# A change to a kernel

A Trainium2 kernel in raw Bass. Each change is traced through the code before it is run; then its result is given, and at the end why.

## The inputs

From the reference program:

~~~python
kernel_name = 'mk_seq_postln_d1_jaxref_r8_d91f28'
~~~

The reference program's inputs, by name, type and shape:

~~~text
L0_attn_x: float32 [8, 512, 256]
L0_attn_w_qkv: float32 [256, 768]
L0_attn_w_out: float32 [256, 256]
L0_ffn_gate_w: float32 [16, 256]
L0_ffn_gate_b: float32 [16]
L0_ffn_w1: float32 [16, 176, 256]
L0_ffn_b1: float32 [16, 176]
L0_ffn_w2: float32 [16, 256, 176]
L0_ffn_b2: float32 [16, 256]
L0_ffn_w3: float32 [16, 176, 256]
L0_ffn_b3: float32 [16, 176]
L0_ffn_ws1: float32 [352, 256]
L0_ffn_bs1: float32 [352]
L0_ffn_ws2: float32 [256, 352]
L0_ffn_bs2: float32 [256]
L0_ffn_ws3: float32 [352, 256]
L0_ffn_bs3: float32 [352]
~~~

## The kernel

This version passes the check below. Parts that the changes do not touch are left out, as marked.

~~~python
from contextlib import ExitStack
import numpy as np
import concourse.bass as bass
from concourse import mybir
P = 128
B, S, D = 8, 512, 256
HEADS, HD = 16, 16
E, H, HS, TOP_K = 16, 176, 352, 6
KD = D // P
QT = S // P
GH = 4
NG = HEADS // GH
# ... lines 13 to 18 left out
T_ALL = B * S
PAY = 276
ID_COL = D + E
CAP = T_ALL + P
UNUSED_ROW = E * CAP
PAD_RUNS = 16
BLOCKS = 207
UNROLL = 8
LAST_BLOCKS = BLOCKS % UNROLL
HK = H // 2
UP, W2_AT = 2 * H, 4 * H
W_COLS = W2_AT + 2 * D
W_E = 2 * W_COLS
BIAS_AT, BIAS_K, DOWN_K = 96, 98, 100
ST = 3
# ... lines 34 to 40 stand in the diff
MASKED = -1e30
TAKEN = -3.0e38
TWO_ONES = float(np.array([0x3F803F80], np.uint32).view(np.float32)[0])
# ... lines 44 to 49 left out
assert SF % ST_BANKS == 0
# ... lines 51 to 59 left out
MISC = {
    (0, 0): "m", (0, 1): "q0", (0, 2): "k0", (0, 3): "v0", (0, 4): "v1", (0, 5): "q1", (0, 6): "k1", (0, 7): "t0",
    (1, 1): "t1", (1, 2): "m", (1, 4): "p0", (1, 5): "p1",
    (2, 1): "m", (2, 4): "x0", (2, 5): "x1",
# ... lines 64 to 96 left out
QK = NEXT_BATCH[:4]
BATCH_BEFORE = ("t0", "t1", "p0", "p1", "x0", "x1", "r", "d")
# ... lines 99 to 107 left out
SCATTERS_LAST.update({(1, s): 1 for s in (0, 2, 3, 4, 5)})
SCATTERS_LAST.update({(2, s): 1 for s in (0, 1, 2, 3, 6, 7)})
SCATTERS_LAST.update({(3, 0): 1, (3, 1): 1, (3, 2): 2, (3, 3): 1, (3, 4): 2})
# ... lines 111 to 126 stand in the diff
LATE_W_AT = {3: ((0, 0),), 4: ((0, 1),), 7: ((1, 0),), 8: ((1, 1),), 11: ((2, 0),), 12: ((2, 1),), 15: ((3, 0), (3, 1))}
LATE_LOAD_AT = {5: 0, 8: 1, 12: 2, 15: 3}
# ... lines 129 to 139 stand in the diff
def fills_of(g, s):
    done = sum(FILLS_OF_SUB[g][:s])
    return tuple(range(done, done + FILLS_OF_SUB[g][s]))
# ... lines 143 to 145 left out
    first, last = isinstance(b, int) and b == 0, isinstance(b, int) and b == B - 1
    if first and stage in BATCH_BEFORE:
        return False
    return not (last and (stage in NEXT_BATCH or (stage == "m" and g == NG - 1)))
# ... lines 150 to 162 left out
assert len(MISC) % 2 == 0
def epilogue_fill(stage):
    return fill_of(FILLS_BEFORE_EPILOGUE + EPILOGUE.index(stage) + 1)
def postln_layer(nc, xT, x, wqk, wv, wo, gw, gb, ws, we, b13, b2s, out):
# ... lines 167 to 172 left out
    def sem(name):
        return ctx.enter_context(nc.semaphore(name))
    def sb(name, shape, dt=fp32, where=ctx):
        return where.enter_context(nc.sbuf_tensor(name, shape, dt))
    def sa(name, shape, dt=fp32):
        return sb(name, shape, dt, phase_a)
    with ctx:
# ... lines 180 to 241 left out
        before = sa("before", [P, P], bf16)
# ... lines 243 to 267 left out
        w_raw = [sb(f"w_raw{n}", [P, W_COLS], where=phase_w) for n in range(2)]
# ... lines 269 to 274 left out
        sb("raw_end", [P, 2 * W_COLS - 4 * KD * P * 2 - 2 * H])
        late_raw = sb("late_raw", [P, W_COLS], where=phase_l)
        phase_l.close()
        hidden = [sb(f"hidden{n}", [P, HT_TOK]) for n in range(2)]
        h_hi = [sb(f"h_hi{n}", [P, HT_TOK], f32r) for n in range(2)]
        h_lo = [sb(f"h_lo{n}", [P, HT_TOK], f32r) for n in range(2)]
        X1T = [sb(f"x1T_{n}", [P, 2, KD, HT_TOK], f32r) for n in range(2)]
        w_shared = sb("ws_hi_lo", [P, ST, 2, 6, P], f32r)
        W = [w_shared[:, :, n] for n in range(2)]
        z_sb = [sb(f"z_sb{n}", [P, HALF, D], where=phase_z) for n in range(2)]
        x1T_raw = [sb(f"x1T_raw{n}", [P, KD, HT_TOK], where=phase_z) for n in range(2)]
        phase_z.close()
        y_sb = [sb(f"y_sb{n}", [P, D]) for n in range(4)]
        xb = [sb(f"xb{n}", [P, PAY]) for n in range(4)]
# ... lines 289 to 300 stand in the diff
        st = [psum[:, n, :] for n in range(ST_BANKS)]
        sm = [psum[:, n, :] for n in (2, 4, 5)]
# ... lines 303 to 307 left out
        y_ps = [psum[:, 4 + n, :] for n in range(2)]
        xt_ps = [psum[:, n, :] for n in (2, 6)]
        ht_ps = [psum[:, n, :] for n in (3, 7)]
# ... lines 311 to 360 left out
        passed_pool = sem("passed_pool")
# ... lines 362 to 374 left out
        late_loaded = [sem(f"late_loaded{n}") for n in range(len(x1T_late))]
# ... lines 376 to 378 left out
        h_hi_done = sem("h_hi_done")
        h_lo_done = sem("h_lo_done")
        down_done = sem("down_done")
        z_done = sem("z_done")
        z_stored = [sem(f"z_stored{n}") for n in range(2)]
# ... lines 384 to 396 left out
        y_full = sem("y_full")
        y_out = sem("y_out")
# ... lines 399 to 411 stand in the diff
        LAST = B - 1
        STEPS_R = 11
# ... lines 414 to 419 stand in the diff
        def raw_x1T(hc):
            if hc == HC1 + 1:
                return X1T[hc % 2][:, 1].bitcast(fp32), x1T_loaded[hc % 2], 16 * (hc // 2 + 1)
            if hc < HC1 + 1:
                return x1T_raw[hc % 2], x1T_loaded[hc % 2], 16 * (hc // 2 + 1)
            return x1T_late[hc - HC1 - 2], late_loaded[hc - HC1 - 2], 16
        def rows_of(flat, hc):
            rows = flat[hc * HT_TOK:hc * HT_TOK + HT_TOK]
            if hc == HC1 + 1:
                return rows.rearrange("(q p) d -> p q d", p=P)
            return rows.rearrange("(p q) d -> p q d", q=HALF)
        def in_order(src, dst, hc):
            if hc == HC1 + 1:
                return src[:], dst
            return (src[:].rearrange("p k (t q) -> p k q t", q=HALF), dst.rearrange("p k (q t) -> p k q t", q=HALF))
        def split_x1_of(T):
            if T // ST + 1 == HC1:
                return HC1 if T % ST == 0 else None
            return T // ST + 1 if T % ST == 1 and T // ST + 1 < HALVES else None
        def tokens_of(rows, t):
            return rows[t * S:t * S + S].rearrange("(q p) d -> p q d", p=P)
        def settle(eng, passed):
            eng.sem_inc(passed, 1)
        def moved(j0, k):
            return j0 + (k // UNROLL) * UNROLL, k % UNROLL
        def by_blocks(eng, body):
            for turn in range(LATE_TURNS):
                body(UNROLL * turn, turn == 0, False)
            with eng.Fori(0, BLOCKS // UNROLL - LATE_TURNS) as turn:
                body(UNROLL * turn + LATE_TURNS * UNROLL, False, False)
            body(BLOCKS - LAST_BLOCKS, False, True)
# ... lines 451 to 459 stand in the diff
            sp.dma_start(xT_raw[:], xT[0]).then_inc(xT_loaded, 16)
            sp.dma_start(wv_raw, wv).then_inc(w_loaded, 16)
# ... lines 462 to 464 left out
            def load_stack(nb, par, half):
                stacks = ((stack_q[par], Q_BLOCKS), (stack_k[par], K_BLOCKS))
                for n, part in ((0, 0), (1, 0), (0, 1), (0, 2), (1, 1), (1, 2)):
# ... lines 468 to 470 left out
                    bank, count = fill_of(tile + 1) if nb == 0 else fill_no(nb - 1, key_of(QK[tile]))
                    ready, value = ((misc_free[bank], count), (part_m_done, 4 * nb + tile + 1),
# ... lines 473 to 530 left out
            def load_x1T(hc):
                buf, loaded, _ = raw_x1T(hc)
                sp.wait_ge(x1_stored, STORED * (hc // 2 + 2))
                sp.dma_start(buf[:], x1T_of(hc)).then_inc(loaded, 16)
# ... lines 535 to 544 left out
            def store_pads():
                sp.wait_ge(pads_set, 16)
                sp.wait_ge(pad_rows_done, 1)
                for e in range(0, E, 4):
# ... lines 549 to 551 left out
                    for n, r in enumerate(rows):
                        tiles, pads = TILES_TO_PADS
                        sp.wait_ge(down_done, PADS_FROM + (e + n) * tiles // pads)
# ... lines 555 to 565 left out
            def load_late_w(m):
                if m == 0:
                    sp.wait_ge(down_done, T1)
# ... lines 569 to 571 left out
            def load_blocks(j0, first, last):
# ... lines 573 to 577 left out
                if first:
# ... lines 579 to 581 left out
                    sp.wait_ge(x1T_lo_done, HC1 + 1)
                for k in range(blocks_of(last)):
                    if not (first and k < 4):
                        sp.wait_ge(xt_full, j0 + (k - 3))
                        sp.wait_ge(xb_used, j0 + (k - 3))
# ... lines 587 to 597 stand in the diff
            sp.dma_start(bias[:], b13).then_inc(small_loaded, 16)
            sp.dma_start(b2_rows[:], b2s).then_inc(small_loaded, 16)
            load_stack(0, 0, 0)
# ... lines 601 to 605 left out
            late = T_ALL + P - HC1 * HT_TOK
            sp.dma_start(z_d[HC1 * HT_TOK:T_ALL + P].rearrange("(q p) d -> p q d", p=P),
                         b2_rows[:].unsqueeze(1).to_broadcast([P, late // P, D])).then_inc(z_set, 16)
            sp.dma_start(x1_d[T_ALL:T_ALL + P], b2_rows[:]).then_inc(z_set, 16)
# ... lines 610 to 612 left out
            sp.dma_start(pads_d, pad_block[:]).then_inc(pads_set, 16)
            for b in range(B):
                iteration(b, b % 2)
# ... lines 616 to 624 stand in the diff
                    load_final(i, src, dst)
# ... lines 626 to 633 stand in the diff
            def fill(no, banks=shared):
                bank, count = no
                pe.wait_ge(misc_free[bank], count - 1)
# ... lines 637 to 644 left out
            def scores_for_max(G, par, g, f):
# ... lines 646 to 651 left out
                for i, h in enumerate(heads):
# ... lines 653 to 809 left out
            def epilogue(t):
# ... lines 811 to 815 left out
                for stage in EPILOGUE_AT.get(t, ()):
                    misc_stage(B, 0, stage, fill(epilogue_fill(stage), shared_late), LAST % 2)
            def shared_up(T):
                t, hc, n = T % ST, T // ST, bank_of(T)
# ... lines 820 to 823 left out
                if T in (T1, T1 + 1):
                    pe.wait_ge(hb_done, BLOCKS - 1 + T - T1)
                elif T >= 2:
                    pe.wait_ge(hidden_done, T - 1)
                src = X1T[hc % 2]
                for i in range(2):
                    last = three_pass(uv_ps[n][:, i * HT_TOK:(i + 1) * HT_TOK], lambda a, k: W[a][:, t, 2 * i + k, :],
                                      lambda b, k: src[:, b, k, :])
                last.then_inc(uv_tile_full, 1)
            def shared_down(T):
                t, hc, n = T % ST, T // ST, bank_of(T)
# ... lines 835 to 846 stand in the diff
            def block_tables():
                pe.wait_ge(table_step, TABLE_STEPS)
# ... lines 849 to 853 left out
            def x_rows(j0, k):
                pe.wait_ge(xb_loaded[k % 4], 4 * j0 + 16 * (k // 4 + 1))
                for d in range(KD):
                    last = nc.tensor.transpose(xt_ps[k % 2][:, d * P:d * P + P], xb[k % 4][:, d * P:d * P + P], ident[:])
                last.then_inc(xt_full, 1)
            def block_up(j0, k, at, first):
# ... lines 860 to 862 left out
                else:
                    pe.wait_ge(hidden_done, T1 - 1 + k)
                pe.wait_ge(x_lo_done, j0 + (k + 1))
                nc.tensor.matmul(uv, select[0:BIAS_K, :], w_flat[0:BIAS_K, bass.ds(at + W_COLS + W2_AT, UP)],
# ... lines 867 to 881 left out
            def block_down(j0, k, at, early):
# ... lines 883 to 885 left out
                else:
                    pe.wait_ge(z_done, HC1 - 1 + k)
# ... lines 888 to 896 left out
                last.then_inc(y_full, 1)
            def blocks(j0, first, last):
# ... lines 899 to 905 left out
                count = blocks_of(last)
# ... lines 907 to 939 left out
            end, k = BLOCKS - LAST_BLOCKS, LAST_BLOCKS - 1
# ... lines 941 to 951 left out
        def _(act):
# ... lines 953 to 964 left out
            def split_w(i):
# ... lines 966 to 976 left out
                else:
# ... lines 978 to 980 left out
                    copy(w_all[:, e, 0, W2_AT:W_COLS], w_raw[i % 2][:, W2_AT:W_COLS], row_mask[:, 0:1]).then_inc(
# ... lines 982 to 988 left out
            def misc_stage(b, g, stage, no, misc=None):
# ... lines 990 to 992 left out
                bank, count = no
                act.wait_ge(misc_full[bank], count)
# ... lines 995 to 1075 left out
            for n, stage in enumerate(PROLOGUE[:-1]):
                misc_stage(-1, 0, stage, fill_of(n + 1), PROLOGUE_BANKS[n])
                if n == K_BY_ACT:
                    bank, count = fill_of(n + 1)
                    act.wait_ge(misc_free[bank], count)
# ... lines 1081 to 1095 left out
            def silu(T):
                n = bank_of(T)
                act.wait_ge(uv_tile_full, T + 1)
                if T >= 2:
                    act.wait_ge(h_lo_done, T - 1)
                nc.scalar.activation(hidden[n][:], uv_ps[n][:, 0:HT_TOK], ACT.Silu,
                                     bias=bias[:, 0, T % ST:T % ST + 1]).then_inc(gated_done, 1)
            def high(T):
                act.wait_ge(hidden_done, T + 1)
                if T >= 2:
                    act.wait_ge(down_done, T - 1)
                copy(h_hi[bank_of(T)][:], hidden[bank_of(T)][:]).then_inc(h_hi_done, 1)
            def high_x(j0, k, early):
# ... lines 1109 to 1111 left out
                copy(xb_hi[k % 2][:], xt_ps[k % 2][:, 0:D].rearrange("p (d t) -> p d t", d=KD)).then_inc(x_hi_done, 1)
            def high_h(j0, k, early):
                act.wait_ge(ht_full, j0 + (k + 1))
                if not (early and k < 2):
                    act.wait_ge(y_full, j0 + (k - 1))
                elif k == 0:
                    act.wait_ge(hb_ones, 2)
                copy(hb_hi[k % 2][0:HK], ht_ps[k % 2][0:HK, 0:D].rearrange("p (d t) -> p d t", d=KD)).then_inc(
# ... lines 1120 to 1125 left out
            def weigh(j0, k, early):
                act.wait_ge(y_full, j0 + (k + 1))
                act.wait_ge(combine_done, j0 + (k + 1))
                if not (early and k < 4):
# ... lines 1130 to 1136 stand in the diff
                e = W_ORDER[W_FRONT - ST + m]
                if half == 0:
# ... lines 1139 to 1149 left out
                else:
                    copy(w_all[:, e, 0, W2_AT:W_COLS], late_raw[:, W2_AT:W_COLS], row_mask[:, 0:1]).then_inc(
                        late_w_hi, 1)
            def blocks(j0, first, last):
                for k in range(blocks_of(last)):
# ... lines 1155 to 1158 left out
                    if not (last and k == LAST_BLOCKS - 1):
                        high_x(*moved(j0, k + 1), first)
                    block_silu(j0, k, first)
                    if first and k < 2:
                        store_z(HC1 - 2 + k)
                    if first and k == 2:
                        load_x1T(HC1 + 1)
                    for m, half in LATE_W_AT.get(j0 + k, ()) if isinstance(j0, int) else ():
                        split_late_w(m, half)
# ... lines 1168 to 1174 stand in the diff
            act.wait_ge(small_loaded, 32)
            def load_x1T(hc):
                buf, loaded, _ = raw_x1T(hc)
                act.wait_ge(x1_stored, STORED * (hc // 2 + 2))
                act.wait_ge(x1T_lo_done, hc - 1)
                if hc == HC1 + 1:
                    act.wait_ge(uv_tile_full, T1)
                act.dma_start(buf[:], x1T_of(hc)).then_inc(loaded, 16)
# ... lines 1183 to 1185 left out
            def store_z(hc):
                act.wait_ge(z_done, hc + 1)
                act.dma_start(rows_of(z_d, hc), z_sb[hc % 2][:]).then_inc(z_stored[hc % 2], 16)
# ... lines 1189 to 1192 left out
            for T in range(T1):
                if T == SOFTMAX_TILE:
                    router_softmax(LAST)
                silu(T)
                if T == 0:
                    load_x1T(2)
# ... lines 1199 to 1217 left out
            end, k = BLOCKS - LAST_BLOCKS, LAST_BLOCKS - 1
# ... lines 1219 to 1239 left out
        def _(dve):
            def split_w(i):
                dve.wait_ge(wt_hi, i + 1)
                if i < ST:
                    nc.vector.tensor_tensor(W[1][:, i],
                                            w_raw[i % 2][:, 0:6 * P].rearrange("p (s n) -> p s n", s=6),
                                            W[0][:, i].bitcast(fp32), ALU.subtract).then_inc(wt_lo, 1)
                else:
                    e = W_ORDER[i - ST]
                    nc.vector.tensor_tensor(w_all[:, e, 1, :], w_raw[i % 2][:], w_all[:, e, 0, :].bitcast(fp32),
                                            ALU.subtract).then_inc(wt_lo, 1)
            def low_x1(hc):
# ... lines 1252 to 1254 left out
                low = in_order(src, X1T[hc % 2][:, 1], hc)[1]
                nc.vector.tensor_tensor(low, raw, high, ALU.subtract).then_inc(x1T_lo_done, 1)
# ... lines 1257 to 1277 left out
            def misc_stage(b, tp, stage, no):
                t = b - 1
                if stage[0] == "p":
                    f = int(stage[1])
                    bank, count = no
                    dve.wait_ge(misc_full[bank], count)
# ... lines 1284 to 1287 left out
                    nc.vector.tensor_tensor(x1p[tp][:, 2 * f:2 * f + 2, 0:D],
                                            banks_of(b)[bank].rearrange("p (q d) -> p q d", q=2),
                                            x_res[:, 2 * f:2 * f + 2, :], ALU.add).then_inc(misc_free[bank], 1)
# ... lines 1291 to 1295 left out
            def rest_of(nb, tile, no):
                dve.wait_ge(misc_free[no[0]], no[1])
                nc.vector.tensor_tensor(rest[:, tile % 2, :], rest[:, tile % 2, :],
                                        parts[tile % 2][0][:, tile // 2, :], ALU.subtract).then_inc(rest_done, 1)
            def low_x_of(nb):
                dve.wait_ge(xT_hi_done, nb + 1)
                nc.vector.tensor_tensor(XT[1][:], xT_raw[:], XT[0][:].bitcast(fp32), ALU.subtract).then_inc(
                    xT_lo_done, 1)
            def split_shift(G, gpar, no, step):
                high, mid, low = shift_parts[gpar]
                if step == 0:
                    dve.wait_ge(misc_free[no[0]], no[1])
                    nc.vector.tensor_tensor(shift_rest[:], shift[:], high[:], ALU.subtract).then_inc(shift_step, 1)
# ... lines 1309 to 1311 left out
                else:
                    dve.wait_ge(shift_step, 3 * G + 2)
                    nc.vector.tensor_tensor(low[:], shift_rest[:], mid[:], ALU.subtract).then_inc(shift_step, 1)
# ... lines 1315 to 1318 left out
            def norm_rows(G, g):
# ... lines 1320 to 1322 left out
                nc.vector.tensor_tensor(dst.rearrange("p q (h d) -> p q h d", h=GH), rows[:, :, :, 0:HD],
                                        recip[:].unsqueeze(3).to_broadcast([P, QT, GH, HD]),
                                        ALU.mult).then_inc(rows_used, 1)
            def route(t, tp, no, part):
                base = STEPS_R * t
                if part == 0:
# ... lines 1329 to 1332 left out
                    nc.vector.tensor_tensor(logits[:], rows[:, :, 0:E], logit_lo[:], ALU.add).then_inc(
                        misc_free[no[0]], 1)
                elif part == 1:
# ... lines 1336 to 1338 left out
                    nc.vector.tensor_tensor(logits[:], logits[:], top[:].unsqueeze(2).to_broadcast([P, QT, E]),
                                            ALU.subtract).then_inc(router_step, 1)
                elif part == 2:
# ... lines 1342 to 1346 left out
                    nc.vector.tensor_tensor(gate[:], expo[:], total[:].unsqueeze(2).to_broadcast([P, QT, E]),
                                            ALU.mult).then_inc(router_step, 1)
                elif part == 3:
                    dve.wait_ge(router_step, base + 6)
                    nc.vector.tensor_tensor(biased[:, :, 0:E], gate[:],
                                            gate_b[:].unsqueeze(1).to_broadcast([P, QT, E]),
                                            ALU.add).then_inc(router_step, 1)
# ... lines 1354 to 1358 left out
                else:
# ... lines 1360 to 1368 left out
                    nc.vector.scalar_tensor_tensor(x1p[tp][:, :, D:ID_COL], marked[:, :, 0:E], TAKEN, gate[:],
                                                   ALU.is_equal, ALU.mult).then_inc(router_step, 1)
                    nc.vector.tensor_scalar(chosen[:], marked[:, :, 0:E], TAKEN, None, ALU.is_equal).then_inc(
                        router_step, 1)
            def rank(t, tp, no):
                bank, count = no
                full = banks_of(t + 1)[bank]
                dve.wait_ge(misc_full[bank], count)
                nc.vector.tensor_tensor(place[:], full[:, 0:QT * E].rearrange("p (q e) -> p q e", q=QT),
                                        carry[:].unsqueeze(1).to_broadcast([P, QT, E]), ALU.add).then_inc(rank_step, 1)
                dve.wait_ge(rank_step, RANKED * t + 1)
                nc.vector.tensor_tensor(carry[:], full[:, QT * E:QT * E + E], carry[:], ALU.add).then_inc(
                    misc_free[bank], 1)
                nc.vector.tensor_tensor(place[:], place[:], chosen[:], ALU.mult).then_inc(rank_step, 1)
# ... lines 1383 to 1388 left out
                nc.vector.tensor_scalar(index[tp][:].rearrange("p (q k) -> p q k", q=QT), top_place[:, :, 0:TOP_K],
                                        1.0, None, ALU.subtract).then_inc(index_done, 1)
            def expert_rows(no):
                dve.wait_ge(misc_free[no[0]], no[1])
                nc.vector.tensor_scalar(pad_rows[:], carry[0:1, :], 1.0, None, ALU.subtract).then_inc(pad_rows_done, 1)
# ... lines 1394 to 1398 left out
                nc.vector.tensor_scalar(skip[:], n_blocks[:], -float(P), float(CAP), ALU.mult, ALU.add).then_inc(
                    table_step, 1)
                settle(dve, passed_dve)
                nc.vector.tensor_tensor_scan(last_block[:], scan_ones[:], n_blocks[:], 0.0, ALU.mult,
                                             ALU.add).then_inc(table_step, 1)
            def block_rows():
# ... lines 1405 to 1410 left out
                nc.vector.tensor_tensor(skipped[:], passed_e[:], skip[:].unsqueeze(1).to_broadcast([P, 2, E]),
                                        ALU.mult).then_inc(table_step, 1)
                dve.wait_ge(table_step, 7)
                nc.vector.reduce_sum(skipped_rows[:], skipped[:], AX.X).then_inc(table_step, 1)
                nc.vector.tensor_scalar(of_block[:, 2:4], expert_of[:], float(W_E), None, ALU.mult).then_inc(table_step, 1)
                dve.wait_ge(table_step, 9)
                nc.vector.scalar_tensor_tensor(of_block[:, 0:2], block_no[:], float(P), skipped_rows[:], ALU.mult,
                                               ALU.add).then_inc(table_step, 1)
# ... lines 1419 to 1508 left out
            for n, ((hi, lo), raw, names) in enumerate(
# ... lines 1510 to 1512 left out
                nc.vector.tensor_tensor(lo[:].rearrange(names), raw, hi[:].bitcast(fp32).rearrange(names),
                                        ALU.subtract).then_inc(w_lo_done, 1)
                if n == 0:
                    dve.wait_ge(xT_hi_done, 1)
                    nc.vector.tensor_tensor(XT[1][:], xT_raw[:], XT[0][:].bitcast(fp32), ALU.subtract).then_inc(
                        xT_lo_done, 1)
            dve.wait_ge(w_hi_done, 4)
            nc.vector.tensor_tensor(GW[:, :, E:2 * E], gw_raw[:], GW[:, :, 0:E].bitcast(fp32),
                                    ALU.subtract).then_inc(w_lo_done, 1)
# ... lines 1522 to 1529 left out
            nc.vector.tensor_tensor(row_mask[:], scan_ones[:, 0:1], ident[:, BIAS_AT + 1:BIAS_AT + 2],
                                    ALU.subtract).then_inc(mask_set, 1)
            dve.wait_ge(mask_set, 2)
            nc.vector.tensor_tensor(row_mask[:], row_mask[:], ident[:, BIAS_AT + 3:BIAS_AT + 4],
                                    ALU.subtract).then_inc(mask_set, 1)
# ... lines 1535 to 1542 left out
            def hide(T):
                n = bank_of(T)
                dve.wait_ge(gated_done, T + 1)
                nc.vector.scalar_tensor_tensor(hidden[n][:], uv_ps[n][:, HT_TOK:2 * HT_TOK],
                                               bias[:, 1, T % ST:T % ST + 1], hidden[n][:], ALU.add,
                                               ALU.mult).then_inc(hidden_done, 1)
            def low(T):
                dve.wait_ge(h_hi_done, T + 1)
                n = bank_of(T)
                nc.vector.tensor_tensor(h_lo[n][:], hidden[n][:], h_hi[n][:].bitcast(fp32),
                                        ALU.subtract).then_inc(h_lo_done, 1)
            def shared_out(hc):
                dve.wait_ge(down_done, ST * (hc + 1))
                if hc >= 2:
                    dve.wait_ge(z_stored[hc % 2], 16 * (hc // 2))
                nc.vector.tensor_tensor(z_sb[hc % 2][:], y_ps[hc % 2].rearrange("p (q d) -> p q d", q=HALF),
                                        b2_rows[:].unsqueeze(1).to_broadcast([P, HALF, D]), ALU.add).then_inc(z_done, 1)
            def low_x(j0, k, early):
                dve.wait_ge(x_hi_done, j0 + (k + 1))
                nc.vector.tensor_tensor(xb_lo[k % 2][:], xt_ps[k % 2][:, 0:D].rearrange("p (d t) -> p d t", d=KD),
                                        xb_hi[k % 2][:].bitcast(fp32), ALU.subtract).then_inc(x_lo_done, 1)
            def low_h(j0, k):
                dve.wait_ge(hb_hi_done, j0 + (k + 1))
                nc.vector.tensor_tensor(hb_lo[k % 2][0:HK], ht_ps[k % 2][0:HK, 0:D].rearrange("p (d t) -> p d t", d=KD),
                                        hb_hi[k % 2][0:HK].bitcast(fp32), ALU.subtract).then_inc(hb_lo_done, 1)
            def weights_of(j0, k):
                nc.vector.scalar_tensor_tensor(pick[:, k % 4, :], expert_no[:], block_e[:, bass.ds(j0 + k, 1)],
                                               xb[k % 4][:, D:ID_COL], ALU.is_equal, ALU.mult,
# ... lines 1571 to 1573 left out
            def block_hide(j0, k):
                dve.wait_ge(silu_done, j0 + (k + 1))
                nc.vector.tensor_tensor(hb[k % 2][:], uv_ps[k % 2][:, H:2 * H], hb[k % 2][:], ALU.mult).then_inc(
                    hb_done, 1)
            def split_late_w(m, half):
                e = W_ORDER[W_FRONT - ST + m]
                cols = slice(W2_AT * half, W_COLS if half else W2_AT)
                dve.wait_ge(late_w_hi, 2 * m + half + 1)
                nc.vector.tensor_tensor(w_all[:, e, 1, cols], late_raw[:, cols], w_all[:, e, 0, cols].bitcast(fp32),
                                        ALU.subtract).then_inc(late_w_lo, 1)
            def blocks(j0, first, last):
                for k in range(blocks_of(last)):
                    if not (first and k < 2):
                        low_h(*moved(j0, k - 2))
                    if not (last and k == LAST_BLOCKS - 1):
                        low_x(*moved(j0, k + 1), first)
                        weights_of(*moved(j0, k + 1))
                    block_hide(j0, k)
                    if first and k == 0:
# ... lines 1593 to 1625 stand in the diff
                nc.vector.tensor_tensor(t_lo[:, k, :], t_raw[:, k, :], t_hi[:, k, :].bitcast(fp32),
                                        ALU.subtract).then_inc(t_lo_done, 1)
            for T in range(T1):
                for stage in EPILOGUE_AT.get(T - 1, ()):
                    if stage[0] in "tx":
                        low_t(stage)
                if T == T1 - 1:
                    shared_out(HC1 - 2)
                hide(T)
                if T >= 1:
                    low(T - 1)
# ... lines 1637 to 1640 left out
                if T >= 5 and (T - 5) % ST == 0 and T < T1 - 1:
# ... lines 1642 to 1645 left out
            low(T1 - 1)
            by_blocks(dve, blocks)
            end, k = BLOCKS - LAST_BLOCKS, LAST_BLOCKS - 1
            low_h(end, k - 1)
            hide(T1)
            low_h(end, k)
            hide(T1 + 1)
            low(T1)
            low_x1(HC1 + 1)
# ... lines 1655 to 1671 stand in the diff
                pool.wait_ge(exp_done, SF * G + (4, 8, 10, 12)[kt])
                settle(pool, passed_pool)
# ... lines 1674 to 1676 left out
            def split_x(nb):
                pool.wait_ge(xT_hi_done, nb + 1)
                nc.gpsimd.tensor_tensor(XT[1][:], xT_raw[:], XT[0][:].bitcast(fp32), ALU.subtract).then_inc(
                    xT_lo_done, 1)
            def misc_stage(b, g, stage, no):
                t = b - 1
                if stage[0] in "tx":
                    k = int(stage[1])
                    pool.wait_ge(misc_free[no[0]], no[1])
                    nc.gpsimd.tensor_tensor(t_lo[:, k, :], t_raw[:, k, :], t_hi[:, k, :].bitcast(fp32),
                                            ALU.subtract).then_inc(t_lo_done, 1)
            def last_part(nb, tile):
                part, half = parts[tile % 2], tile // 2
                pool.wait_ge(part_m_done, 4 * nb + (tile + 1))
                nc.gpsimd.tensor_tensor(part[2][:, half, :], rest[:, tile % 2, :], part[1][:, half, :],
                                        ALU.subtract).then_inc(part_l_done, 1)
            def inverse_std(ready, step, c):
                tiles = slice(0, QT)
                pool.wait_ge(ready, 4 * c + 4)
                settle(pool, passed_pool)
                nc.gpsimd.tensor_scalar(var_eps[:, tiles], mean_var[:, tiles, 1], EPS, None, ALU.add).then_inc(
# ... lines 1698 to 1747 left out
            nc.gpsimd.iota(pad_block[:, ID_COL:ID_COL + 1].bitcast(i32), pattern=[[1, 1]], base=T_ALL,
# ... lines 1749 to 1754 left out
            nc.gpsimd.iota(step[:], pattern=[[CAP, E], [P, T_ALL // P]], base=1, channel_multiplier=0,
# ... lines 1756 to 1760 left out
            for tile in range(4):
                last_part(0, tile)
# ... lines 1763 to 1773 stand in the diff
                    pool.wait_ge(scattered[n], 16 * SCATTERS * (B // 2))
                for n in range(2):
# ... lines 1776 to 1782 left out
            def add_rows(j0, k, early):
                pool.wait_ge(y_out, j0 + (k + 1))
                if not (early and k < 2):
# ... lines 1786 to 1792 stand in the diff
                settle(pool, passed_pool)
                nc.gpsimd.indirect_dma_start(
                    out=(x1_d, z_d)[k % 2][:, :], out_offset=bass.IndirectOffsetOnAxis(ap=tokens[:, k:k + 1], axis=0),
                    in_=y_sb[k % 4][:], in_offset=None, compute_op=ALU.add).then_inc(added[k % 2], 16)
# ... lines 1797 to 1799 left out
            def final_sum(m):
                i = FINAL_ORDER[m]
                pool.wait_ge(fin_loaded[i], 32)
                nc.gpsimd.tensor_tensor(fin_x[i][:], fin_x[i][:], fin_z[i][:], ALU.add).then_inc(fin_sum, 1)
# ... lines 1804 to 1807 left out
            for n in range(SCATTERS):
                tiles, scatters = TILES_TO_SCATTERS
                pool.wait_ge(down_done, PACED_FROM + n * tiles // scatters)
                scatter(LAST, LAST % 2, n)
            bias_rows()
            by_blocks(pool, blocks)
# ... lines 1814 to 1835 stand in the diff
    x = f["L0_attn_x"]
    wqkv = f["L0_attn_w_qkv"].reshape(KD, P, 3, 2, HEADS // 2, HD)
# ... lines 1838 to 1842 left out
    for n, (w, bias) in enumerate((("L0_ffn_ws1", "L0_ffn_bs1"), ("L0_ffn_ws3", "L0_ffn_bs3"))):
# ... lines 1844 to 1850 left out
    we = np.zeros((E, P, W_COLS), np.float32)
    for n, name in enumerate(("L0_ffn_w1", "L0_ffn_w3")):
# ... lines 1853 to 1888 left out
~~~

## The check

Each version is built for the chip and then run in the instruction-level simulator with its race detector on. The run must end, and the outputs must be finite and agree with the reference within bounds. A version can fail by a data race, a semaphore race, a deadlock, NaN or inf, wrong values, a read of memory that it has not written, or a refusal by the build. The simulator fills memory that was never written with NaN and refuses most reads of bytes that still belong to an earlier tile.

## Change 1, to the kernel above

~~~diff
--- before.py
+++ after.py
@@ -34,7 +34,7 @@
 HALF = 2
 HT_TOK = HALF * P
 HALVES = T_ALL // HT_TOK
-HC1 = 10
+HC1 = 9
 T1 = ST * HC1
 T_SH = ST * HALVES
 EPS = 1e-5
@@ -111,16 +111,16 @@
 RANK_AT = (0, 0)
 ROWS_TILE = 1
 FIRST_W_AT = {(0, 4): 0, (1, 0): 1, (1, 4): 2, (2, 0): 3, (2, 6): 4, (3, 2): 5}
-EPILOGUE_AT = {2: ("t0", "t1"), 4: ("p0", "p1"), 6: ("x0", "x1"), 8: ("r",), 10: ("d",)}
-NORMALIZE_TILE, SOFTMAX_TILE, STORE_X1_TILE, RANK_TILE = 5, 9, 8, 10
+EPILOGUE_AT = {2: ("t0", "t1"), 4: ("p0", "p1"), 7: ("x0", "x1"), 9: ("r",), 12: ("d",)}
+NORMALIZE_TILE, SOFTMAX_TILE, STORE_X1_TILE, RANK_TILE = 5, 10, 9, 12
 SCATTERS_UP_TO_INVERSE = 9
-TABLE_TILES = (11, 12, 14)
+TABLE_TILES = (13, 14, 16)
 W_ITEMS = ST + E
 W_ORDER = (0, 1, 14, 2, 3, 4, 5, 6, 7, 8, 9, 10, 11, 12, 13, 15)
 W_ITEM_AT = {2: 6, 4: 7, 6: 8, 9: 9, 12: 10, 15: 11, 18: 12, 21: 13, 24: 14}
 W_LOAD_AT = {15: 12, 18: 13, 21: 14}
-PACED_FROM, TILES_TO_SCATTERS = 9, (2, 3)
-PADS_FROM, TILES_TO_PADS = 13, (3, 4)
+PACED_FROM, TILES_TO_SCATTERS = 10, (1, 2)
+PADS_FROM, TILES_TO_PADS = 14, (1, 2)
 W_FRONT, W_ON_SP = max(W_ITEM_AT.values()) + 1, min(W_LOAD_AT.values())
 LATE_W = W_ITEMS - W_FRONT
 LATE_TURNS = 2
@@ -129,11 +129,13 @@
 LATE_CHECK = 4
 assert all((e - (E - TOP_K)) * T_ALL >= P * UNROLL * (LATE_TURNS + 1) for e in W_ORDER[W_FRONT - ST:])
 AFTER_SCORES, AFTER_ATTEND, AFTER_ROUTER, AFTER_RANK, AFTER_TABLES, AFTER_SCATTER = 2, 5, 9, 12, 13, 15
-FINAL_ORDER = (10, 0, 1, 11, 2, 3, 12, 4, 5, 13, 6, 7, 14, 8, 9, 15)
 FINAL_FIRST = 2
 FINAL_GROUPS = ((0, 4), (4, 8), (8, 12), (12, 14), (14, 16))
 NORMALIZED_BEHIND = 6
-FINAL_FROM = DVE_LOW_UP_TO = T1 + 6
+FINAL_FROM, SUMS_AHEAD = T1 + 8, 3
+NORMALIZED_BY_ACT = T_ALL // HT_TOK - 4
+FINAL_ORDER = (HC1,) + tuple(i for i in range(T_ALL // HT_TOK) if i != HC1)
+assert 2 * T_ALL <= P * (BLOCKS - LAST_BLOCKS - 4) and KD * HT_TOK * (T_ALL // HT_TOK - HC1 - 2) <= 2 * 2 * W_COLS
 SPLIT_FIRST_X1_AT = (3, 4)
 CLEARED, CONSTS = 10, 14
 GAP, GAP2 = 352, 3160
@@ -289,12 +291,13 @@
         w_all = sb("we_hi_lo", [P, E, 2, W_COLS], f32r, phase_b)
         w_flat = w_all[:].rearrange("p e n c -> p (e n c)")
         phase_b.close()
+        x1T_late = [sb(f"x1T_late{n}", [P, KD, HT_TOK]) for n in range(HALVES - HC1 - 2)]
         fin_x = [sb(f"fin_x{n}", [P, HALF, D]) for n in range(HALVES)]
         fin_z = [sb(f"fin_z{n}", [P, HALF, D]) for n in range(HALVES)]
-        x1T_late = [sb(f"x1T_late{n}", [P, KD, HT_TOK]) for n in range(HALVES - HC1 - 2)]
         fin_stats = sb("fin_stats", [P, HALVES, HALF, 6])
         fin_mv = sb("fin_mv", [P, HALVES, HALF, 2])
         fin_var = sb("fin_var", [P, HALVES, HALF])
+        fin_less = sb("fin_less", [P, HALVES, HALF])
         fin_rstd = sb("fin_rstd", [P, HALVES, HALF])
         fin_shift = sb("fin_shift", [P, HALVES, HALF])
         psum = ctx.enter_context(nc.psum_tensor("psum", [P, 8, S], fp32))
@@ -399,13 +402,13 @@
         added = [sem(f"added{n}") for n in range(2)]
         fin_loaded = [sem(f"fin_loaded{n}") for n in range(HALVES)]
         fin_sum = sem("fin_sum")
-        fin_y = sem("fin_y")
         fin_stats_done = sem("fin_stats_done")
         fin_mv_done = sem("fin_mv_done")
         fin_var_done = sem("fin_var_done")
         fin_rstd_done = sem("fin_rstd_done")
         fin_shift_done = sem("fin_shift_done")
         fin_done = sem("fin_done")
+        fin_half_done = sem("fin_half_done")
         out_stored = sem("out_stored")
         block = ctx.enter_context(nc.Block())
         PARTS3 = ((0, 0), (0, 1), (1, 0))
@@ -414,6 +417,7 @@
         STORED = 32
         SCATTERS = QT * TOP_K
         TABLE_STEPS = 11
+        SUM_BANKS = 6
         RANKED = 3
         def x1T_of(hc):
             return x1T_d[hc // 2, :, :, hc % 2 * HT_TOK:hc % 2 * HT_TOK + HT_TOK]
@@ -451,9 +455,11 @@
         def blocks_of(last):
             return LAST_BLOCKS if last else UNROLL
         def bank_of(T):
-            return (T + (T >= T1)) % 2
+            return (T + T1 + (T >= T1)) % 2
         def sum_of(hc):
-            return (hc + (hc >= HC1)) % 2
+            if hc < HC1:
+                return y_ps[(hc + HC1) % 2]
+            return (y_ps[::-1] + xt_ps + ht_ps)[(hc - HC1) % SUM_BANKS]
         @block.sync
         def _(sp):
             sp.dma_start(wqk_raw, wqk).then_inc(wqk_loaded, 16)
@@ -587,11 +593,15 @@
                     sp.dma_start(xb[k % 4][:], xs_d[bass.ds(rows[k], P), :]).then_inc(xb_loaded[k % 4], 16)
                     if isinstance(j0, int) and j0 + k in LATE_LOAD_AT:
                         load_late_w(LATE_LOAD_AT[j0 + k])
+                    if last and k < len(x1T_late):
+                        load_x1T(HC1 + 2 + k)
             def load_final(i, src, dst):
                 sp.dma_start(dst[i][:], rows_of(src, i)).then_inc(fin_loaded[i], 16)
-            def store_final(k):
-                i = FINAL_ORDER[k]
-                sp.wait_ge(fin_done, k + 1)
+            def store_final(m):
+                i = FINAL_ORDER[m]
+                sp.wait_ge(fin_done, m + 1)
+                if m >= NORMALIZED_BY_ACT:
+                    sp.wait_ge(fin_half_done, m - NORMALIZED_BY_ACT + 1)
                 sp.dma_start(rows_of(out, i), fin_x[i][:]).then_inc(out_stored, 16)
             table = tables[:].rearrange("o q j -> o (q j)")
             sp.sem_inc(x1_stored, STORED)
@@ -616,9 +626,6 @@
             shared_tiles()
             sp.wait_ge(tables_loaded, 64)
             by_blocks(sp, load_blocks)
-            sp.wait_ge(y_full, BLOCKS)
-            for hc in range(HC1 + 2, HALVES):
-                load_x1T(hc)
             for n, src, dst in ((1, z_d, fin_z), (0, x1_d, fin_x)):
                 sp.wait_ge(added[n], 16 * ((BLOCKS + 1 - n) // 2))
                 for i in FINAL_ORDER[:FINAL_FIRST]:
@@ -626,8 +633,8 @@
             for i in FINAL_ORDER[FINAL_FIRST:]:
                 load_final(i, x1_d, fin_x)
                 load_final(i, z_d, fin_z)
-            for k in range(HALVES):
-                store_final(k)
+            for m in range(HALVES):
+                store_final(m)
             sp.wait_ge(out_stored, 16 * HALVES)
         @block.tensor
         def _(pe):
@@ -835,12 +842,14 @@
                 pe.wait_ge(h_lo_done, T + 1)
                 if t == 0 and hc in (HC1, HC1 + 1):
                     pe.wait_ge(y_out, BLOCKS - 1 + hc - HC1)
-                elif t == 0 and hc >= 2:
+                elif t == 0 and 2 <= hc < HC1:
                     pe.wait_ge(z_done, hc - 1)
+                elif t == 0 and hc >= HC1 + SUM_BANKS:
+                    pe.wait_ge(z_done, hc - SUM_BANKS + 1)
                 for j in range(HALF):
                     for m, (a, b) in enumerate(PARTS3):
                         last = nc.tensor.matmul(
-                            y_ps[sum_of(hc)][:, j * D:j * D + D], (h_hi, h_lo)[a][n][:, j * P:j * P + P],
+                            sum_of(hc)[:, j * D:j * D + D], (h_hi, h_lo)[a][n][:, j * P:j * P + P],
                             W[b][:, t, 4:6, :].rearrange("p d n -> p (d n)"),
                             start=t == 0 and j == 0 and m == 0, stop=t == ST - 1 and m == 2, skip_group_check=True)
                 last.then_inc(down_done, 1)
@@ -1130,7 +1139,7 @@
                     act.wait_ge(added[k % 2], 8 * j0 + 16 * (k // 2 - 1))
                 elif k == 0:
                     for n in range(2):
-                        act.wait_ge(z_stored[n], 16 * (HC1 // 2))
+                        act.wait_ge(z_stored[n], 16 * ((HC1 + 1 - n) // 2))
                 nc.scalar.activation(y_sb[k % 4][:], y_ps[k % 2][:, 0:D], ACT.Copy,
                                      scale=combine[:, k:k + 1]).then_inc(y_out, 1)
             def split_late_w(m, half):
@@ -1168,7 +1177,7 @@
             def normalized(m):
                 i = FINAL_ORDER[m]
                 act.wait_ge(fin_shift_done, [first <= m for first, _ in FINAL_GROUPS].count(True))
-                for q in range(HALF):
+                for q in range(HALF if m < NORMALIZED_BY_ACT else 1):
                     last = nc.scalar.activation(fin_x[i][:, q, :], fin_x[i][:, q, :], ACT.Identity,
                                                 bias=fin_shift[:, m, q:q + 1], scale=fin_rstd[:, m, q:q + 1])
                 last.then_inc(fin_done, 1)
@@ -1593,33 +1602,32 @@
                         shared_out(HC1 - 1)
                     for m, half in LATE_W_AT.get(j0 + k, ()) if isinstance(j0, int) else ():
                         split_late_w(m, half)
+            def final_add(m):
+                i = FINAL_ORDER[m]
+                dve.wait_ge(down_done, ST * (i + 1))
+                dve.wait_ge(fin_sum, m + 1)
+                nc.vector.tensor_tensor(fin_x[i][:], sum_of(i).rearrange("p (q d) -> p q d", q=HALF), fin_x[i][:],
+                                        ALU.add).then_inc(z_done, 1)
             def final_stats(m):
                 i = FINAL_ORDER[m]
-                dve.wait_ge(fin_sum, m + 1)
                 if i >= HC1:
-                    dve.wait_ge(down_done, ST * (i + 1))
-                    nc.vector.tensor_tensor(fin_x[i][:], y_ps[sum_of(i)].rearrange("p (q d) -> p q d", q=HALF), fin_x[i][:],
-                                            ALU.add).then_inc(z_done, 1)
                     dve.wait_ge(z_done, i + 1)
+                else:
+                    dve.wait_ge(fin_sum, m + 1)
                 for q in range(HALF):
                     last = nc.vector.bn_stats(fin_stats[:, m, q, :], fin_x[i][:, q, :])
                 last.then_inc(fin_stats_done, 1)
+            def final_aggregate(m):
                 dve.wait_ge(fin_stats_done, m + 1)
                 settle(dve, passed_dve)
                 for q in range(HALF):
                     last = nc.vector.bn_aggr(fin_mv[:, m, q, :], fin_stats[:, m, q, :])
                 last.then_inc(fin_mv_done, 1)
-                for first, end in FINAL_GROUPS:
-                    if m == end - 1:
-                        units = slice(first, end)
-                        dve.wait_ge(fin_mv_done, m + 1)
-                        nc.vector.tensor_scalar(fin_var[:, units, :], fin_mv[:, units, :, 1], EPS, None,
-                                                ALU.add).then_inc(fin_var_done, 1)
-            def final_shift(k):
-                units = slice(*FINAL_GROUPS[k])
-                dve.wait_ge(fin_rstd_done, k + 1)
-                nc.vector.scalar_tensor_tensor(fin_shift[:, units, :], fin_mv[:, units, :, 0], -1.0,
-                                               fin_rstd[:, units, :], ALU.mult, ALU.mult).then_inc(fin_shift_done, 1)
+            def normalized_half(m):
+                i = FINAL_ORDER[m]
+                dve.wait_ge(fin_shift_done, [first <= m for first, _ in FINAL_GROUPS].count(True))
+                nc.vector.tensor_scalar(fin_x[i][:, 1, :], fin_x[i][:, 1, :], fin_rstd[:, m, 1:2], fin_shift[:, m, 1:2],
+                                        ALU.mult, ALU.add).then_inc(fin_half_done, 1)
             def low_t(stage):
                 no, k = epilogue_fill(stage), int(stage[1])
                 dve.wait_ge(misc_free[no[0]], no[1])
@@ -1655,17 +1663,20 @@
             for T in range(T1 + 2, FINAL_FROM + HALVES):
                 if T < T_SH:
                     hide(T)
-                if T - 1 < DVE_LOW_UP_TO:
+                if T - 1 < T_SH:
                     low(T - 1)
                 if T < T_SH and split_x1_of(T) is not None:
                     low_x1(split_x1_of(T))
                 m = T - FINAL_FROM
-                for k, (_, end) in enumerate(FINAL_GROUPS):
-                    if m == end + 1:
-                        final_shift(k)
+                if m >= 0 and FINAL_ORDER[m] >= HC1:
+                    final_add(m)
+                if m >= 1:
+                    final_aggregate(m - 1)
                 if m >= 0:
                     final_stats(m)
-            final_shift(len(FINAL_GROUPS) - 1)
+            final_aggregate(HALVES - 1)
+            for m in range(NORMALIZED_BY_ACT, HALVES):
+                normalized_half(m)
         @block.gpsimd
         def _(pool):
             def mask(G, kt):
@@ -1763,11 +1774,6 @@
             split_x(1)
             for b in range(B):
                 iteration(b, b % 2)
-            def low(T):
-                pool.wait_ge(h_hi_done, T + 1)
-                n = bank_of(T)
-                nc.gpsimd.tensor_tensor(h_lo[n][:], hidden[n][:], h_hi[n][:].bitcast(fp32),
-                                        ALU.subtract).then_inc(h_lo_done, 1)
             def bias_rows():
                 pool.wait_ge(wt_lo, W_FRONT)
                 for n in range(2):
@@ -1786,7 +1792,7 @@
                     pool.wait_ge(added[k % 2], 8 * j0 + 16 * (k // 2))
                 elif k == 0:
                     for n in range(2):
-                        pool.wait_ge(z_stored[n], 16 * (HC1 // 2))
+                        pool.wait_ge(z_stored[n], 16 * ((HC1 + 1 - n) // 2))
                     pool.wait_ge(z_set, 32)
                 else:
                     pool.wait_ge(x1_stored, STORED * (B + 1))
@@ -1814,22 +1820,27 @@
             def final_inverse(k):
                 first, end = FINAL_GROUPS[k]
                 units = slice(first, end)
-                pool.wait_ge(fin_var_done, k + 1)
+                pool.wait_ge(fin_mv_done, end)
+                settle(pool, passed_pool)
+                nc.gpsimd.tensor_scalar(fin_var[:, units, :], fin_mv[:, units, :, 1], EPS, None,
+                                        ALU.add).then_inc(fin_var_done, 1)
+                nc.gpsimd.tensor_scalar(fin_less[:, units, :], fin_mv[:, units, :, 0], -1.0, None,
+                                        ALU.mult).then_inc(fin_var_done, 1)
+                pool.wait_ge(fin_var_done, 2 * k + 2)
                 nc.gpsimd.tensor_tensor(fin_rstd[:, units, :], fin_var[:, units, :],
                                         half_neg[:, 0:HALF * (end - first)].rearrange("p (m q) -> p m q", q=HALF),
                                         ALU.pow).then_inc(fin_rstd_done, 1)
-            for T in range(DVE_LOW_UP_TO, FINAL_FROM + HALVES):
-                m = T - FINAL_FROM
-                if T < T_SH:
-                    low(T)
-                if m == 0:
-                    final_sum(0)
-                    final_sum(1)
+                pool.wait_ge(fin_rstd_done, k + 1)
+                nc.gpsimd.tensor_tensor(fin_shift[:, units, :], fin_less[:, units, :], fin_rstd[:, units, :],
+                                        ALU.mult).then_inc(fin_shift_done, 1)
+            for m in range(SUMS_AHEAD):
+                final_sum(m)
+            for m in range(HALVES):
                 for k, (_, end) in enumerate(FINAL_GROUPS):
                     if m == end:
                         final_inverse(k)
-                if m + 2 < HALVES:
-                    final_sum(m + 2)
+                if m + SUMS_AHEAD < HALVES:
+                    final_sum(m + SUMS_AHEAD)
             final_inverse(len(FINAL_GROUPS) - 1)
 def laid_out(i):
     f = {k: np.asarray(v) for k, v in i.items()}
~~~

### Trace

1. Hunks in order.
- Constants: HC1 10→9, T1 30→27. Epilogue, table, pacing and pad tiles move. FINAL_ORDER, FINAL_FROM=T1+8=35, SUMS_AHEAD=3 and NORMALIZED_BY_ACT=12 are set, and an assert is added.
- Memory: `x1T_late` (now 5 tensors) goes ahead of `fin_x`/`fin_z`; `fin_less` is new.
- Semaphores: `fin_y` goes, `fin_half_done` comes. SUM_BANKS=6.
- `bank_of` is remapped, and `sum_of` is remapped over PSUM banks 2 to 7.
- SP: late x1T loads move into the last blocks, the `y_full` wait goes, and `store_final` gets a second wait.
- PE: `shared_down` waits and target change.
- ACT: `z_stored` counts change; only q=0 is normalized from m=12.
- DVE: `final_add`, `final_aggregate` and `normalized_half` appear; every `low` is here.
- Pool: its `low` goes; `final_inverse` also makes variance, negated mean and shift.

2. Asserts and space. 2*4096=8192 <= 128*(207-7-4)=25088. W_COLS=1216, and 2*256*5=2560 <= 4864. The final tensors take 2560+8192+8192 floats plus 384 for the small ones, 19328 floats, inside `w_all`'s 16*2432=38912, whose place they reuse. No growth.

3. Parity of `bank_of`. T=25 → (25+27)%2=0, T=26 → 1, T=27 → 55%2=1, T=28 → 0, T=29 → 1. Block k=0 uses `uv_ps[0]` and waits `hidden_done, T1 - 1 + k`=26, so hide(25), bank index 0, is done. Block 1 waits 27, index 1. On return, T=27 waits hb_done 206 (block 205, k=5, index 1), and T=28 waits 207 (block 206, index 0). T=29 waits hidden_done 28, which is hide(27), index 1. All match.

4. Does h_hi[1] survive from T=26 to T=27? `high(27)` waits down_done 26 only. It also waits hidden_done 28, behind uv_tile_full 28, and the Trainium skill says matmuls complete in program order, so down(26), issued ahead of up(27), is complete. This closes.

5. `sum_of` before the blocks: hc=7 → y_ps[0], hc=8 → y_ps[1]. `block_down` waits z_done 8+k: 8 covers hc=7 for k=0, 9 covers hc=8 for k=1. For hc 2..8 `z_done, hc - 1` covers hc-2, the same bank. Good.

6. `sum_of` after the blocks: hc 9→bank 5, 10→4, 11→2, 12→6, 13→3, 14→7, 15→5. hc=9 waits y_out 206, block 205's read of bank 5. hc=10 waits 207, block 206's read of bank 4. hc=11 to 14 have no new wait: do the readers of `xt_ps` and `ht_ps` finish first? `block_up` waits `x_lo_done, j0 + (k + 1)`, and low_x follows x_hi_done, so both readers of banks 2 and 6 precede up(206). `low_h` reads banks 3 and 7 after high_h, and the last hb_lo_done must precede the down matmul that consumes hb_lo; its printed wait is left out. y_out 207, already awaited for hc=10, follows y_full 207, so those reads are finished anyway. hc=15 waits z_done 10, which is final_add of hc 9. Closed.

7. z_done counting. shared_out gives 9. FINAL_ORDER is 9,0..8,10..15, so adds bring 10, then 11..16 in hc order; `z_done, i + 1` fits each. The pre-block loop reaches shared_out(6) at T=23, T=26 gives 7, blocks give 8; none skipped.

8. z_stored counts. Parity 0 holds hc 0,2,4,6,8: five stores, 16*(10//2)=80. Parity 1 holds four: 16*(9//2)=64. The old common formula would be short for parity 0; the new one is exact in ACT and Pool. `late`=4096+128-2304=1920, 15 rows of 128.

9. x1T loads. hc=9 waits 16*(9//2+1)=80, five odd loads. hc=10 uses X1T[0][:,1] and waits 96, six even loads; its load waits uv_tile_full 27, past the last use by hc 8, and x1T_lo_done 9. hc=11..15 index late buffers 0..4. The ACT lines issuing hc 3..9 are left out.

10. Do late loads overwrite weights in use? The five buffers cover expert 0 and the first 128 columns of expert 1. At k=0 of the last group SP has waited xt_full 197. Each expert has at most 4096 rows, 32 blocks, so experts 0 and 1 end by block 64. PE completes in order, so their reads are over. The split writes of those experts precede these reads.

11. The removed `y_full` wait. fin_z loads wait added[1]=16*103, which reaches block 205; block 206 may still read weights. fin_z[9] and fin_z[0] sit at floats 15360 and 10752, experts 6 and 4. Could block 206 be one of these? That would need experts up to 6 to fill over 200 of 207 blocks, which is 25600 rows or more less padding, when all assignments total 24576. Experts 0..6 can reach at most 24576 rows, 192 full blocks plus at most seven partial ones, 199 blocks. Block 206 lies beyond. fin_x loads wait added[0]=16*104, every even block. DRAM z_d receives odd blocks only, so the waits cover its adds too.

12. DVE final loop, T=29..50. T=29: hide(29), low(28). T=48: low(47), the last; the Pool copy of `low` is gone, so h_lo_done has one producer. T=31 splits hc 11, T=43 hc 15. T=35, m=0: final_add of hc 9 needs down_done 30 and fin_sum 1; low(34) was issued, so PE can reach down(29). T=45: hc 10. T=50: hc 15 needs 48, and low(47) was issued two trips before.

13. Can Pool and DVE stall each other? Pool issues sums 0..2, then 3..6, then inverse(0) awaiting fin_mv_done 4. DVE gives that at m=4 before stats(4), needing fin_sum 4 only. At m=12 inverse(2) wants 12: DVE first runs final_add(12), needing fin_sum 13; 15 were issued. At m=14 all 16 are issued. inverse(4) wants 16, from the trailing aggregate. No cycle.

14. New Pool arithmetic. `fin_var_done` gains two per group; wait 2k+2 fits. rstd is awaited by `fin_rstd_done, k + 1` before shift. `fin_less` is written for the same units before its read. All operands are SBUF fp32, no PSUM on Pool. fin_mv is read behind the full group count.

15. Final halves. ACT writes q=0 and DVE q=1 for m=12..15, with [P,1] fp32 scalars, both legal. Both wait shift counts 4,4,5,5. DVE reaches them after its last aggregate, so group 5 can be produced. `store_final` waits fin_half_done 1..4 and fin_done 13..16. ACT's call site of `normalized` is left out; its old lag of 6 puts group 0 at T=41 and DVE supplies the means at T=39, so the printed parts fit it.

16. Earlier stages. Rank and `("d",)` are both at 12 (both 10 before), softmax follows r by one tile, tables start one tile after rank. Scatter waits peak at 10+23//2=21, pads at 14+15//2=21, both below T1=27; W_ITEM_AT ends at 24. Fill banks of the epilogue against the flipped first tiles rest on left-out lines.

17. Weighing. No printed count, bank or range fails. The riskiest new access is the late x1T load over `w_all`, closed by `sp.wait_ge(xt_full, j0 + (k - 3))` with the expert bound of the assert; next comes fin_z without `y_full`, closed by the row total. The leftover risk is bank parity in unseen epilogue lines. The forecast is a pass.

Verdict before the run: it passes the check (chance of passing: 80 in 100).

### Result

The version failed with a data race.

~~~text
PsumBankConflict: PSUM bank conflict (core 0): DVE READ(psum) and the earlier PE WRITE(psum) both use PSUM bank 4, partitions 0-31, and nothing orders them: the earlier instruction is PE instruction #3192 and engine DVE is only synchronized with PE instructions through #3186.
Prior Instruction I-5554 :  PE Matmult out=[dt.float32@psum_set+2304:[[4096, 128], [1, 256]]] in=[dt.float32r@ws_hi_lo_set+512:[[4608, 128], [1, 256]], dt.float32r@h_lo0_set+128:[[256, 128], [1, 128]]] start_tensor_calc=False stop_tensor_calc=False tile_size=(128, 128) tile_position=(0, 0)  update:S[down_done]++1
Current Instruction I-13272 : DVE TensorTensor wait:S[down_done]>=3 out=[dt.float32@z_sb0_set:[[512, 128], [1, 512]]] in=[dt.float32@psum_set+2048:[[4096, 128], [1, 512]], dt.float32@b2_rows_set:[[256, 128], [0, 2], [1, 256]]] op=AluOpType.add  update:S[z_done]++1
~~~

## Trying a fix

The message's current instruction is `shared_out(0)`: it waits for `down_done` 3, writes `z_sb0` and reads `psum+2048`, bank 4, which is `y_ps[0]`. The earlier PE matmul writes `psum+2304`, the second half of bank 4, from `h_lo0`, and carries the increment of `down_done`. `bank_of(3)` is (3+27)%2=0, so this is `shared_down(3)`, hc=1, whose increment makes 4. Change 1 made `sum_of` return `y_ps[(hc + HC1) % 2]`: with `HC1` 9, hc=0 accumulates in bank 5 and hc=1 in bank 4. `shared_out` still reads `y_ps[hc % 2]`, the other bank for every hc below 9. Step 5 checked only the writer. The reader needs the same mapping. `final_add` already uses `sum_of`.

~~~diff
--- before.py
+++ after.py
@@ -1565,5 +1565,5 @@
                 if hc >= 2:
                     dve.wait_ge(z_stored[hc % 2], 16 * (hc // 2))
-                nc.vector.tensor_tensor(z_sb[hc % 2][:], y_ps[hc % 2].rearrange("p (q d) -> p q d", q=HALF),
+                nc.vector.tensor_tensor(z_sb[hc % 2][:], sum_of(hc).rearrange("p (q d) -> p q d", q=HALF),
                                         b2_rows[:].unsqueeze(1).to_broadcast([P, HALF, D]), ALU.add).then_inc(z_done, 1)
             def low_x(j0, k, early):
~~~

`shared_out(0)` now reads bank 5, whose three tiles `down_done` 3 covers; hc=1 writes bank 4, and hc=2 returns to bank 5 only behind `z_done` 1. hc=7 and hc=8 free `y_ps[0]` and `y_ps[1]` for blocks 0 and 1, as `block_down` expects. No count or space changes. The early stop may have hidden a later fault, above all in the left-out epilogue banks or the late loads, but the printed waits there hold. Chance of passing: 83 in 100.

The patched version passed the check.

The run bears out the bank mismatch, and no second fault shows; the patched version was not run on a chip. The patch cures the fault: the add reads the bank that `shared_down` filled, with no new wait and no overlap or part of the change given up. Restoring `hc % 2` in `sum_of` would be another place.

## Why change 1 failed

The deciding rule is in the code: reader and writer must name one bank, and only then do the `down_done` and `z_done` waits guard the read. Before the change `sum_of(hc)` gave `hc % 2` for every hc below `HC1`, with no `HC1` added to the index, so the two expressions agreed for every half-chunk before the blocks.

A chip would be harmed (not run). The Trainium skill's PSUM page says overlapping access by two engines to one bank and quadrant raises `PSUM_COLLISION` and can return wrong data. Even without overlap, the add would take another bank than the one that holds its own sums.

The trace in hindsight. The forecast was wrong, and step 5 is where it went wrong. It closed with "`z_done, hc - 1` covers hc-2, the same bank. Good." That took for granted that the instruction raising `z_done` reads the bank the writer uses. Putting hc=0 into both formulas, 9 % 2 = 1 against 0, would have shown that it does not.

Step 7 counted `shared_out` calls but did not look at their operand.

Step 17's "No printed count, bank or range fails" is false for the same reason. It placed the leftover risk of bank parity in unseen epilogue lines while the mismatch was printed. The patched version passed with the change's other hunks as they were, the `z_stored` counts of step 8 and the final loop of step 12 among them.

To carry over. When a change remaps which PSUM bank a producer writes, evaluate the bank expression of every consumer for the same index, including consumers outside the diff. A matching semaphore count does not show that the guarded read names the written bank.
